# A change to a kernel

A Trainium2 kernel in Tile for eight cores. Each change is traced through the code before it is run; then its result is given, and at the end why.

## The inputs

From the reference program:

~~~python
kernel_name = 'mk_adj_resnorm_d2_adj_r2_60d248'
~~~

The reference program's inputs, by name, type and shape, before any split over the cores:

~~~text
x: bfloat16 [32, 256, 128]
adj: bfloat16 [32, 256, 256]
L0_gnn_w_se: bfloat16 [3, 128]
L0_gnn_b_se: bfloat16 [3]
L0_gnn_conv1_w: bfloat16 [128, 128, 1]
L0_gnn_bn1_g: bfloat16 [128]
L0_gnn_bn1_b: bfloat16 [128]
L0_gnn_bn1_m: bfloat16 [128]
L0_gnn_bn1_v: bfloat16 [128]
L0_gnn_conv2_w: bfloat16 [128, 128, 17]
L0_gnn_bn2_g: bfloat16 [128]
L0_gnn_bn2_b: bfloat16 [128]
L0_gnn_bn2_m: bfloat16 [128]
L0_gnn_bn2_v: bfloat16 [128]
L0_gnn_w_msg: bfloat16 [128, 128]
L0_gnn_b_msg: bfloat16 [128]
L0_gnn_w_ih: bfloat16 [384, 256]
L0_gnn_b_ih: bfloat16 [384]
L0_gnn_w_hh: bfloat16 [384, 128]
L0_gnn_b_hh: bfloat16 [384]
L1_gnn_eps: bfloat16 [1]
L1_gnn_W1: bfloat16 [128, 256]
L1_gnn_b1: bfloat16 [256]
L1_gnn_W2: bfloat16 [256, 128]
L1_gnn_b2: bfloat16 [128]
~~~

## The kernel

This version passes the check below. Lines that stand in the diff are not repeated here, as marked.

~~~python
import concourse.bass as bass
from concourse import mybir
from concourse.libnrt import (
    PhysicalAddress,
    get_dma_mask_from_physical,
    logical_to_physical_core_id,
)
ACT = mybir.ActivationFunctionType
ALU = mybir.AluOpType
# ... lines 10 to 16 stand in the diff
    return {
        "x": (R, None, None),
        "adj": (R, None, None),
        "L0_gnn_conv2_w": (R, None, None),
        "L0_gnn_bn2_g": (R,),
        "L0_gnn_bn2_b": (R,),
        "L0_gnn_bn2_m": (R,),
        "L0_gnn_bn2_v": (R,),
        "L0_gnn_w_ih": (R, None),
        "L0_gnn_w_hh": (R, None),
    }
def kernel(tc, ins, outs):
    nc = tc.nc
    out = outs[0]
    I = lambda n: ins[n][tuple(slice(None) for _ in ins[n].shape)]
    L0 = lambda n: I("L0_gnn_" + n)
    L1 = lambda n: I("L1_gnn_" + n)
    with (
        tc.sbuf_pool(name="const", bufs=1) as cp,
# ... lines 36 to 43 stand in the diff
        whhn = cp.tile([48, 128], BF, name="whhn")
        xt = cp.tile([128, 4, 2, 128], BF, name="xt")
        adjn = cp.tile([128, 4, 2, 256], BF, name="adjn")
        vb = cp.tile([128, 12], BF, name="vb")
        wseT = cp.tile([128, 3], BF, name="wseT")
        bseb = cp.tile([128, 3], BF, name="bseb")
        c1n = cp.tile([128, 128], BF, name="c1n")
        wmn = cp.tile([128, 128], BF, name="wmn")
        W1 = cp.tile([128, 256], BF, name="W1")
# ... lines 53 to 82 stand in the diff
        Gb = cp.tile([128, 3, 48], BF, name="Gb")
        GA = cp.tile([128, 18, 8, 16], BF, name="GA")
        GB = cp.tile([128, 3, 8, 48], BF, name="GB")
# ... lines 86 to 130 stand in the diff
            i3 = cc.remote_dma_broadcast_einops(GB[:], Gb[:], remote_sem=cc.sems[2], repeat="R p h f -> S p h R f")
# ... lines 132 to 209 stand in the diff
        xc = cp.tile([128, 4, 256], BF, name="xc")
# ... lines 211 to 344 stand in the diff
                for arm in tc.SwitchCoreId([mybir.EngineType.Pool], n=512):
                    r = arm.logical % 8
                    base = arm.logical - r
                    n4 = arm.node_id_4
                    phys = [logical_to_physical_core_id((base + k) % 128, n4, trn_type="TRN2") for k in range(8)]
                    masks = [get_dma_mask_from_physical(p, phys[0]) for p in phys]
                    if r == 0:
                        if c == 0:
                            cc.wait_entry_barrier(synchronizes=[every[:]])
                        cc.wait_inc(cc.sems[c], sum(m.bit_count() for m in masks[1:]), acquire=[every[:, c]])
# ... lines 355 to 360 stand in the diff
~~~

## The check

Each version is built for the chip and then run in the instruction-level simulator with its race detector on. The run must end, and the outputs must be finite and agree with the reference within bounds. A version can fail by a data race, a semaphore race, a deadlock, NaN or inf, wrong values, a read of memory that it has not written, or a refusal by the build. The simulator fills memory that was never written with NaN and refuses most reads of bytes that still belong to an earlier tile. Tile gives a tile its slot at its first write; tiles of one tag take their slots in the order in which the code first writes them, while other ready work may be reordered; a deadlock over slots is found when the kernel is built. The race detector takes semaphore waits and drains, with what follows from them, as order. Queue order serves between TensorE's matmuls and transposes, except in the row-tile case below; on another engine it does not order a compute instruction's write after an earlier compute instruction's read, whatever the distance. It also counts as data races, when nothing orders them, two engines on one PSUM bank and 32-partition quadrant, reads included; two matmuls from different row tiles of one tiling mode into one bank and quadrant; and two Pool instructions in which different Q7 cores both read or both write the same 16 partitions, the cores being counted from each operand's start partition. A wait on an engine's compute instruction covers its earlier compute instructions. Most reads of SBUF or PSUM bytes last written under another tensor's name are refused, padding included.

## Change 1, to the kernel above

~~~diff
--- before.py
+++ after.py
@@ -10,7 +10,6 @@
 BF = mybir.dt.bfloat16
 F32 = mybir.dt.float32
 EPS = 1e-5
-GROUPS = [[0, 1], [2, 3]]
 CHIP = [list(range(8))]
 def input_shard_spec():
     R = ("core_a", "core_b", "hbm")
@@ -36,8 +35,11 @@
         tc.sbuf_pool(name="work", bufs=2) as wp,
         tc.psum_pool(name="ps", bufs=8) as pp,
     ):
+        g, v, act, pe = nc.gpsimd, nc.vector, nc.scalar, nc.tensor
         def psum(shape, dt=F32):
             return pp.tile(shape, dt, tag="ps", name="ps")
+        def zero(eng, t, pat):
+            eng.memset(t[:].rearrange(pat).bitcast(F32), 0.0)
         w2n = cp.tile([16, 128 * 17], BF, name="w2n")
         bn2 = cp.tile([16, 4], BF, name="bn2")
         wihn = cp.tile([48, 256], BF, name="wihn")
@@ -53,30 +55,44 @@
         W2 = cp.tile([128, 2, 128], BF, name="W2")
         b2b = cp.tile([128, 128], BF, name="b2b")
         epsb = cp.tile([128, 1], BF, name="epsb")
-        bmz = cp.tile([128, 4, 128], BF, name="bmz")
+        bmz = cp.tile([128, 128], BF, name="bmz")
         e0 = cp.tile([128, 128], BF, name="e0")
-        nc.sync.dma_start(out=w2n[:], in_=L0("conv2_w").rearrange("o i k -> o (i k)"))
-        nc.sync.dma_start(out=xt[:], in_=I("x").rearrange("b (p t) d -> p b t d", t=2))
-        for j, n in enumerate(("bn2_v", "bn2_g", "bn2_m", "bn2_b")):
-            nc.scalar.dma_start(out=bn2[:, j : j + 1], in_=L0(n).rearrange("(p f) -> p f", f=1))
+        def col(n):
+            return n.rearrange("(p f) -> p f", f=1)
+        v.memset(bmz[:].bitcast(F32), 0.0)
+        xv = I("x").rearrange("b (p t) d -> p b t d", t=2)
+        av = I("adj").rearrange("b (p t) m -> p b t m", t=2)
+        nc.sync.dma_start(out=xt[:, 0:2], in_=xv[:, 0:2])
+        act.dma_start(out=bn2[:, 0:1], in_=col(L0("bn2_v")))
+        nc.sync.dma_start(out=xt[:, 2:4], in_=xv[:, 2:4])
+        act.dma_start(out=bn2[:, 1:2], in_=col(L0("bn2_g")))
+        nc.sync.dma_start(out=adjn[:, 0:2], in_=av[:, 0:2])
+        act.dma_start(out=w2n[:], in_=L0("conv2_w").rearrange("o i k -> o (i k)"))
+        act.dma_start(out=wseT[:], in_=L0("w_se").rearrange("k d -> d k"))
+        nc.sync.dma_start(out=vb[:, 0:1], in_=col(L0("bn1_v")))
+        g.dma_start(out=bseb[:], in_=L0("b_se").rearrange("(o k) -> o k", o=1).to_broadcast([128, 3]))
+        act.dma_start(out=c1n[:], in_=L0("conv1_w").rearrange("o i k -> o (i k)"))
+        nc.sync.dma_start(out=adjn[:, 2:4], in_=av[:, 2:4])
+        act.dma_start(out=wmn[:], in_=L0("w_msg"))
+        g.dma_start(out=vb[:, 1:2], in_=col(L0("bn1_g")))
+        nc.sync.dma_start(out=bn2[:, 2:3], in_=col(L0("bn2_m")))
+        nc.sync.dma_start(out=bn2[:, 3:4], in_=col(L0("bn2_b")))
+        g.dma_start(out=vb[:, 2:3], in_=col(L0("bn1_m")))
+        g.dma_start(out=vb[:, 3:4], in_=col(L0("bn1_b")))
+        g.dma_start(out=bmz[0:1, :], in_=L0("b_msg").rearrange("(o d) -> o d", o=1))
         nc.sync.dma_start(out=wihn[:], in_=L0("w_ih"))
         nc.sync.dma_start(out=whhn[:], in_=L0("w_hh"))
-        nc.sync.dma_start(out=wseT[:], in_=L0("w_se").rearrange("k d -> d k"))
-        nc.sync.dma_start(out=bseb[:], in_=L0("b_se").rearrange("(o k) -> o k", o=1).to_broadcast([128, 3]))
-        nc.sync.dma_start(out=adjn[:], in_=I("adj").rearrange("b (p t) m -> p b t m", t=2))
-        nc.scalar.dma_start(out=c1n[:], in_=L0("conv1_w").rearrange("o i k -> o (i k)"))
-        nc.scalar.dma_start(out=wmn[:], in_=L0("w_msg"))
-        for j, n in enumerate(("bn1_v", "bn1_g", "bn1_m", "bn1_b")):
-            nc.sync.dma_start(out=vb[:, j : j + 1], in_=L0(n).rearrange("(p f) -> p f", f=1))
         nc.sync.dma_start(out=vb[:, 4:7], in_=L0("b_ih").rearrange("(g p) -> p g", p=128))
         nc.sync.dma_start(out=vb[:, 7:10], in_=L0("b_hh").rearrange("(g p) -> p g", p=128))
-        nc.sync.dma_start(out=vb[:, 10:12], in_=L1("b1").rearrange("(g p) -> p g", p=128))
+        nc.sync.dma_start(out=epsb[:], in_=L1("eps").rearrange("(o d) -> o d", o=1).to_broadcast([128, 1]))
         nc.sync.dma_start(out=W1[:], in_=L1("W1"))
         nc.sync.dma_start(out=W2[:], in_=L1("W2").rearrange("(j p) d -> p j d", p=128))
+        nc.sync.dma_start(out=vb[:, 10:12], in_=L1("b1").rearrange("(g p) -> p g", p=128))
         nc.sync.dma_start(out=b2b[:], in_=L1("b2").rearrange("(o d) -> o d", o=1).to_broadcast([128, 128]))
-        nc.sync.dma_start(out=epsb[:], in_=L1("eps").rearrange("(o d) -> o d", o=1).to_broadcast([128, 1]))
         ident = cp.tile([128, 128], BF, name="ident")
-        ident4 = cp.tile([128, 128], BF, name="ident4")
+        half = cp.tile([128, 128], BF, name="half")
+        cen = cp.tile([128, 128], BF, name="cen")
+        ncen = cp.tile([128, 128], BF, name="ncen")
         nexp = cp.tile([128, 8], F32, name="nexp")
         fs = cp.tile([128, 2], F32, name="fs")
         Ga = cp.tile([128, 18, 16], BF, name="Ga")
@@ -86,45 +102,74 @@
         gtok = cp.tile([128, 8, 128], BF, name="gtok")
         hpad = cp.tile([128, 4, 272], BF, name="hpad")
         every = cp.tile([128, 4, 8, 256], BF, name="every")
-        g = nc.gpsimd
         g.memset(ident[:], 0.0)
         g.affine_select(out=ident[:], in_=ident[:], compare_op=ALU.not_equal, fill=1.0, base=0, pattern=[[-1, 128]], channel_multiplier=1)
-        g.memset(nexp[:], -0.5)
-        g.memset(Ga[:, 17, :], 0.0)
-        nc.vector.memset(gtok[:].rearrange("p a b -> p (a b)").bitcast(F32), 0.0)
-        nc.vector.memset(hpad[:].rearrange("p a b -> p (a b)").bitcast(F32), 0.0)
-        nc.vector.memset(bmz[:].rearrange("p a b -> p (a b)").bitcast(F32), 0.0)
+        v.memset(nexp[:], -0.5)
+        v.memset(Ga[:, 17, :], 0.0)
+        zero(v, gtok, "p a b -> p (a b)")
+        v.memset(hpad[:, :, 0:8], 0.0)
+        v.memset(hpad[:, :, 264:272], 0.0)
         g.memset(e0[:], 1.0)
         g.affine_select(out=e0[:], in_=e0[:], compare_op=ALU.is_equal, fill=0.0, base=0, pattern=[[0, 128]], channel_multiplier=1)
-        g.memset(fs[:, 0:1], 2.0)
-        g.memset(fs[:, 1:2], -1.0)
+        v.memset(fs[:, 0:1], 2.0)
+        v.memset(fs[:, 1:2], -1.0)
         g.affine_select(out=fs[:, 0:1], in_=fs[:, 0:1], compare_op=ALU.is_ge, fill=0.0, base=2, pattern=[[0, 1]], channel_multiplier=-1)
         g.affine_select(out=fs[:, 1:2], in_=fs[:, 1:2], compare_op=ALU.is_ge, fill=0.0, base=-3, pattern=[[0, 1]], channel_multiplier=1)
-        g.affine_select(out=fs[:, 1:2], in_=fs[:, 1:2], compare_op=ALU.is_ge, fill=0.0, base=4, pattern=[[0, 1]], channel_multiplier=-1)
-        nc.scalar.dma_start(out=bmz[0:1, :, :], in_=L0("b_msg").rearrange("(o a d) -> o a d", o=1, a=1).to_broadcast([1, 4, 128]))
-        nc.vector.tensor_scalar(ident4[:], ident[:], 4.0, None, op0=ALU.mult)
+        g.affine_select(out=fs[:, 1:2], in_=fs[:, 1:2], compare_op=ALU.is_ge, fill=0.0, base=8, pattern=[[0, 1]], channel_multiplier=-1)
         t2 = cp.tile([16, 4], F32, name="t2")
         dg = cp.tile([16, 16], BF, name="dg")
         bhl = cp.tile([16, 2], BF, name="bhl")
-        nc.vector.tensor_scalar(t2[:, 0:1], bn2[:, 0:1], EPS, None, op0=ALU.add)
+        v.tensor_scalar(t2[:, 0:1], bn2[:, 0:1], EPS, None, op0=ALU.add)
         g.tensor_tensor(out=t2[:, 1:2], in0=t2[:, 0:1], in1=nexp[0:16, 0:1], op=ALU.pow)
-        nc.vector.tensor_tensor(t2[:, 2:3], t2[:, 1:2], bn2[:, 1:2], op=ALU.mult)
-        nc.vector.tensor_scalar(dg[:], ident[0:16, 0:16], t2[:, 2:3], None, op0=ALU.mult)
-        nc.vector.tensor_tensor(t2[:, 3:4], t2[:, 2:3], bn2[:, 2:3], op=ALU.mult)
-        nc.vector.tensor_tensor(t2[:, 0:1], bn2[:, 3:4], t2[:, 3:4], op=ALU.subtract)
-        nc.vector.tensor_copy(bhl[:, 0:1], t2[:, 0:1])
-        nc.vector.tensor_tensor(bhl[:, 1:2], t2[:, 0:1], bhl[:, 0:1], op=ALU.subtract)
+        v.tensor_tensor(t2[:, 2:3], t2[:, 1:2], bn2[:, 1:2], op=ALU.mult)
+        v.tensor_scalar(dg[:], ident[0:16, 0:16], t2[:, 2:3], None, op0=ALU.mult)
+        v.tensor_tensor(t2[:, 3:4], t2[:, 2:3], bn2[:, 2:3], op=ALU.mult)
+        v.tensor_tensor(t2[:, 0:1], bn2[:, 3:4], t2[:, 3:4], op=ALU.subtract)
+        v.tensor_copy(bhl[:, 0:1], t2[:, 0:1])
+        v.tensor_tensor(bhl[:, 1:2], t2[:, 0:1], bhl[:, 0:1], op=ALU.subtract)
+        xT = cp.tile([128, 4, 256], BF, name="xT")
+        xTf = xT[:].rearrange("p a b -> p (a b)")
+        for h in range(2):
+            px = psum([128, 512], BF)
+            for i in range(4):
+                pe.transpose(px[:, i * 128 : i * 128 + 128], xt[:, 2 * h + i // 2, i % 2, :], ident[:])
+            if h == 0:
+                v.tensor_copy(xTf[:, 0:512], px[:])
+            else:
+                act.copy(xTf[:, 512:1024], px[:])
+        G = cp.tile([128, 8, 128], BF, name="G")
+        F = cp.tile([128, 8, 128], BF, name="F")
+        nsq = cp.tile([128, 8], F32, name="nsq")
+        s2 = cp.tile([128, 8, 3], F32, name="s2")
+        Gf = G[:].rearrange("p a b -> p (a b)")
+        Ff = F[:].rearrange("p a b -> p (a b)")
+        for h in range(2):
+            sl = slice(4 * h, 4 * h + 4)
+            pse = psum([128, 4, 3])
+            for i in range(4):
+                c = (4 * h + i) * 128
+                pe.matmul(pse[:, i, :], lhsT=xTf[:, c : c + 128], rhs=wseT[:], start=True, stop=True)
+            v.tensor_tensor(gtok[:, sl, 0:3], pse[:], bseb[:].unsqueeze(1).to_broadcast([128, 4, 3]), op=ALU.add)
+            v.tensor_tensor(s2[:, sl], gtok[:, sl, 0:3], gtok[:, sl, 0:3], op=ALU.mult)
+            v.tensor_tensor(gtok[:, sl, 3:6], gtok[:, sl, 0:3], gtok[:, sl, 0:3], op=ALU.mult)
+            v.tensor_tensor(gtok[:, sl, 6:9], s2[:, sl], gtok[:, sl, 3:6], op=ALU.subtract)
+            v.tensor_reduce(out=nsq[:, sl], in_=s2[:, sl], op=ALU.add, axis=mybir.AxisListType.X, negate=True)
+            pgt = psum([128, 512], BF)
+            for i in range(4):
+                pe.transpose(pgt[:, i * 128 : i * 128 + 128], gtok[:, 4 * h + i, :], ident[:])
+            v.tensor_copy(Gf[:, 512 * h : 512 * h + 512], pgt[:])
+            act.activation(Ff[:, 512 * h : 512 * h + 512], pgt[:], ACT.Identity, bias=fs[:, 1:2], scale=fs[:, 0:1])
         pg = psum([128, 512])
         w2v = w2n[:].rearrange("o (i k) -> o i k", k=17)
         for k in range(17):
-            nc.tensor.matmul(pg[:, k * 16 : k * 16 + 16], lhsT=w2v[:, :, k], rhs=dg[:], start=True, stop=True)
-        nc.tensor.matmul(pg[0:2, 272:288], lhsT=bhl[:], rhs=ident[0:16, 0:16], start=True, stop=True)
+            pe.matmul(pg[:, k * 16 : k * 16 + 16], lhsT=w2v[:, :, k], rhs=dg[:], start=True, stop=True)
+        pe.matmul(pg[0:2, 272:288], lhsT=bhl[:], rhs=ident[0:16, 0:16], start=True, stop=True)
         for h in range(2):
-            nc.tensor.matmul(pg[:, 288 + 48 * h : 336 + 48 * h], lhsT=wihn[:, 128 * h : 128 * h + 128], rhs=ident[0:48, 0:48], start=True, stop=True)
-        nc.tensor.matmul(pg[:, 384:432], lhsT=whhn[:], rhs=ident[0:48, 0:48], start=True, stop=True)
-        nc.vector.tensor_copy(Ga[:, 0:17, :].rearrange("p a b -> p (a b)"), pg[:, 0:272])
-        nc.vector.tensor_copy(Ga[0:2, 17, :], pg[0:2, 272:288])
-        nc.vector.tensor_copy(Gb[:].rearrange("p a b -> p (a b)"), pg[:, 288:432])
+            pe.matmul(pg[:, 288 + 48 * h : 336 + 48 * h], lhsT=wihn[:, 128 * h : 128 * h + 128], rhs=ident[0:48, 0:48], start=True, stop=True)
+        pe.matmul(pg[:, 384:432], lhsT=whhn[:], rhs=ident[0:48, 0:48], start=True, stop=True)
+        v.tensor_copy(Ga[:, 0:17, :].rearrange("p a b -> p (a b)"), pg[:, 0:272])
+        v.tensor_copy(Ga[0:2, 17, :], pg[0:2, 272:288])
+        v.tensor_copy(Gb[:].rearrange("p a b -> p (a b)"), pg[:, 288:432])
         with tc.collective(replica_groups=CHIP, shared_outs=[GA[:], GB[:]], sems=3) as cc:
             i1 = cc.remote_dma_broadcast_einops(GA[:, 0:9], Ga[:, 0:9], remote_sem=cc.sems[0], repeat="R p k o -> S p k R o")
             i2 = cc.remote_dma_broadcast_einops(GA[:, 9:18], Ga[:, 9:18], remote_sem=cc.sems[1], repeat="R p k o -> S p k R o")
@@ -132,78 +177,43 @@
             cc.wait_inc(cc.sems[0], i1, acquire=[GA[:, 0:9]])
             cc.wait_inc(cc.sems[1], i2, acquire=[GA[:, 9:18]])
             cc.wait_inc(cc.sems[2], i3, acquire=[GB[:]])
-        g.memset(every[:].rearrange("p a b c -> p (a b c)").bitcast(F32), 0.0)
-        vf = cp.tile([128, 12], F32, name="vf")
-        nc.vector.tensor_copy(vf[:], vb[:])
-        s1 = cp.tile([128, 4], F32, name="s1")
-        nc.vector.tensor_scalar(s1[:, 0:1], vf[:, 0:1], EPS, None, op0=ALU.add)
-        g.tensor_tensor(out=s1[:, 1:2], in0=s1[:, 0:1], in1=nexp[:, 0:1], op=ALU.pow)
-        sc1 = cp.tile([128, 2], F32, name="sc1")
-        nc.vector.tensor_tensor(sc1[:, 0:1], s1[:, 1:2], vf[:, 1:2], op=ALU.mult)
-        nc.vector.tensor_tensor(s1[:, 2:3], sc1[:, 0:1], vf[:, 2:3], op=ALU.mult)
-        nc.vector.tensor_tensor(sc1[:, 1:2], vf[:, 3:4], s1[:, 2:3], op=ALU.subtract)
-        hb = cp.tile([128, 2], F32, name="hb")
-        nc.vector.tensor_tensor(hb[:], vf[:, 4:6], vf[:, 7:9], op=ALU.add)
-        nc.vector.tensor_scalar(hb[:], hb[:], 0.5, None, op0=ALU.mult)
-        ep1 = cp.tile([128, 1], F32, name="ep1")
-        epsI = cp.tile([128, 128], BF, name="epsI")
-        nc.vector.tensor_scalar(ep1[:], epsb[:], 1.0, None, op0=ALU.add)
-        nc.vector.tensor_scalar(epsI[:], ident[:], ep1[:], None, op0=ALU.mult)
-        xT = cp.tile([128, 4, 256], BF, name="xT")
-        px = psum([128, 1024], BF)
-        for b in range(4):
-            for t in range(2):
-                c = (b * 2 + t) * 128
-                nc.tensor.transpose(px[:, c : c + 128], xt[:, b, t, :], ident[:])
-        xTf = xT[:].rearrange("p a b -> p (a b)")
-        nc.vector.tensor_copy(xTf[:, 0:512], px[:, 0:512])
-        nc.scalar.copy(xTf[:, 512:1024], px[:, 512:1024])
         c1T = cp.tile([128, 128], BF, name="c1T")
         wmT = cp.tile([128, 128], BF, name="wmT")
         pc = psum([128, 256], BF)
-        nc.tensor.transpose(pc[:, 0:128], c1n[:], ident[:])
-        nc.tensor.transpose(pc[:, 128:256], wmn[:], ident[:])
-        nc.vector.tensor_copy(c1T[:], pc[:, 0:128])
-        nc.vector.tensor_copy(wmT[:], pc[:, 128:256])
-        pse = psum([128, 8, 3])
-        for i in range(8):
-            nc.tensor.matmul(pse[:, i, :], lhsT=xTf[:, i * 128 : i * 128 + 128], rhs=wseT[:], start=True, stop=True)
-        nsq = cp.tile([128, 8], F32, name="nsq")
-        s2 = cp.tile([128, 8, 3], F32, name="s2")
-        nc.vector.tensor_tensor(gtok[:, :, 0:3], pse[:], bseb[:].unsqueeze(1).to_broadcast([128, 8, 3]), op=ALU.add)
-        nc.vector.tensor_tensor(s2[:], gtok[:, :, 0:3], gtok[:, :, 0:3], op=ALU.mult)
-        sq = cp.tile([128, 8], F32, name="sq")
-        nc.vector.tensor_reduce(out=sq[:], in_=s2[:], op=ALU.add, axis=mybir.AxisListType.X)
-        nc.vector.tensor_copy(gtok[:, :, 3], sq[:])
-        nc.vector.tensor_tensor(gtok[:, :, 4], sq[:], gtok[:, :, 3], op=ALU.subtract)
-        nc.vector.tensor_scalar(nsq[:], sq[:], -1.0, None, op0=ALU.mult)
-        G = cp.tile([128, 8, 128], BF, name="G")
-        F = cp.tile([128, 8, 128], BF, name="F")
-        pgt = psum([128, 1024], BF)
-        for i in range(8):
-            nc.tensor.transpose(pgt[:, i * 128 : i * 128 + 128], gtok[:, i, :], ident[:])
-        Gf = G[:].rearrange("p a b -> p (a b)")
-        Ff = F[:].rearrange("p a b -> p (a b)")
-        nc.vector.tensor_copy(Gf, pgt[:])
-        nc.vector.tensor_scalar(Ff, Gf, fs[:, 0:1], fs[:, 1:2], op0=ALU.mult, op1=ALU.add)
+        pe.transpose(pc[:, 0:128], c1n[:], ident[:])
+        pe.transpose(pc[:, 128:256], wmn[:], ident[:])
+        v.tensor_copy(c1T[:], pc[:, 0:128])
+        v.tensor_copy(wmT[:], pc[:, 128:256])
+        s1 = cp.tile([128, 4], F32, name="s1")
+        vf = cp.tile([128, 12], F32, name="vf")
+        v.tensor_scalar(s1[:, 0:1], vb[:, 0:1], EPS, None, op0=ALU.add)
+        g.tensor_tensor(out=s1[:, 1:2], in0=s1[:, 0:1], in1=nexp[:, 0:1], op=ALU.pow)
+        sc1 = cp.tile([128, 2], F32, name="sc1")
+        v.tensor_tensor(sc1[:, 0:1], s1[:, 1:2], vb[:, 1:2], op=ALU.mult)
+        v.tensor_tensor(s1[:, 2:3], sc1[:, 0:1], vb[:, 2:3], op=ALU.mult)
+        v.tensor_tensor(sc1[:, 1:2], vb[:, 3:4], s1[:, 2:3], op=ALU.subtract)
         adjT = cp.tile([128, 4, 2, 256], BF, name="adjT")
-        for h in range(2):
-            pa = psum([128, 1024], BF)
-            for bb in range(2):
-                b = 2 * h + bb
-                av = adjn[:, b].rearrange("p t (q u) -> p t u q", u=2)
-                for u in range(2):
-                    for t in range(2):
-                        c = ((bb * 2 + u) * 2 + t) * 128
-                        nc.tensor.transpose(pa[:, c : c + 128], av[:, t, u, :], ident[:])
-            dst = adjT[:, 2 * h : 2 * h + 2].rearrange("p a b c -> p (a b c)")
-            if h == 0:
-                nc.vector.tensor_copy(dst, pa[:])
+        for b in range(4):
+            pa = psum([128, 512], BF)
+            av = adjn[:, b].rearrange("p t (q u) -> p t u q", u=2)
+            for u in range(2):
+                for t in range(2):
+                    c = (u * 2 + t) * 128
+                    pe.transpose(pa[:, c : c + 128], av[:, t, u, :], ident[:])
+            dst = adjT[:, b].rearrange("p b c -> p (b c)")
+            if b % 2 == 0:
+                v.tensor_copy(dst, pa[:])
             else:
-                nc.scalar.copy(dst, pa[:])
+                act.copy(dst, pa[:])
+        hb = cp.tile([128, 2], F32, name="hb")
+        ep1 = cp.tile([128, 1], F32, name="ep1")
+        epsI = cp.tile([128, 128], BF, name="epsI")
+        W2c = cp.tile([128, 2, 128], BF, name="W2c")
+        b2c = cp.tile([128, 128], BF, name="b2c")
+        wm_ = cp.tile([128, 3], F32, name="wm_")
         bias2 = cp.tile([128, 1], F32, name="bias2")
         ones2 = cp.tile([2, 1], BF, name="ones2")
-        nc.vector.memset(ones2[:], 1.0)
+        v.memset(ones2[:], 1.0)
         A = cp.tile([128, 4, 2, 256], BF, name="A")
         msg = cp.tile([128, 4, 2, 128], BF, name="msg")
         xn = cp.tile([128, 4, 256], BF, name="xn")
@@ -211,134 +221,139 @@
         x1 = cp.tile([128, 4, 2, 128], BF, name="x1")
         x1b = cp.tile([128, 4, 2, 128], BF, name="x1b")
         hT = cp.tile([128, 4, 256], BF, name="hT")
-        h1 = cp.tile([128, 2, 4, 256], BF, name="h1")
+        h1 = cp.tile([128, 4, 2, 256], BF, name="h1")
         o = cp.tile([128, 4, 256], BF, name="o")
-        def stage_a(bs):
-            n = len(bs)
-            b0, b1 = bs[0], bs[-1] + 1
-            p1 = psum([128, n * 256])
-            nc.tensor.matmul(p1[:], lhsT=c1T[:], rhs=xT[:, b0:b1, :], start=True, stop=True)
-            nc.scalar.activation(
-                hpad[:, b0:b1, 8:264].rearrange("d b (p t) -> d b t p", t=2),
-                p1[:].rearrange("d (b t p) -> d b t p", b=n, t=2),
+        def stage_a(b):
+            p1 = psum([128, 256])
+            pe.matmul(p1[:], lhsT=c1T[:], rhs=xT[:, b, :], start=True, stop=True)
+            act.activation(
+                hpad[:, b, 8:264].rearrange("d (p t) -> d t p", t=2),
+                p1[:].rearrange("d (t p) -> d t p", t=2),
                 ACT.Relu, bias=sc1[:, 1:2], scale=sc1[:, 0:1])
-            for b in bs:
-                e = wp.tile([128, 2, 256], BF, name="e")
-                pd = psum([128, 2, 256])
-                for u in range(2):
-                    nc.tensor.matmul(pd[:, u, :], lhsT=F[:, b * 2 + u, :], rhs=G[:, b * 2 : b * 2 + 2, :], start=True, stop=True)
-                for u in range(2):
-                    nc.scalar.activation(e[:, u, :], pd[:, u, :], ACT.Exp, bias=nsq[:, b * 2 + u : b * 2 + u + 1], scale=1.0)
-                nc.vector.tensor_tensor(A[:, b], e[:], adjT[:, b], op=ALU.mult)
-                for u in range(2):
-                    dgn = adjT[:, b, u, u * 128 : u * 128 + 128]
-                    g.tensor_tensor(out=dgn, in0=dgn, in1=epsI[:], op=ALU.add)
-            pm = psum([128, n * 2, 128])
-            nc.tensor.matmul(pm[:], lhsT=e0[:], rhs=bmz[:, 0 : 2 * n, :], start=True, stop=False)
-            for j, b in enumerate(bs):
-                for t in range(2):
-                    nc.tensor.matmul(pm[:, j * 2 + t, :], lhsT=xT[:, b, t * 128 : t * 128 + 128], rhs=wmT[:], start=False, stop=(j == n - 1 and t == 1))
-            nc.vector.tensor_scalar(msg[:, b0:b1].rearrange("p a b c -> p (a b c)"), pm[:].rearrange("p a b -> p (a b)"), 0.0, None, op0=ALU.max)
-            pn = psum([128, n, 256])
-            for j, b in enumerate(bs):
-                for u in range(2):
-                    nc.tensor.matmul(pn[:, j, :], lhsT=msg[:, b, u, :], rhs=A[:, b, u, :], start=(u == 0), stop=(u == 1))
-            nc.vector.tensor_copy(xn[:, b0:b1, :], pn[:])
-        def stage_b(bs):
-            n = len(bs)
-            b0, b1 = bs[0], bs[-1] + 1
-            p2 = psum([128, n, 256])
-            nc.tensor.matmul(p2[:].rearrange("d b (p t) -> d b t p", t=2), lhsT=ident[:], rhs=xT[:, b0:b1, :].rearrange("d b (t p) -> d b t p", t=2), start=True, stop=False)
+            pm = psum([128, 2, 128])
+            pe.matmul(pm[:], lhsT=e0[:], rhs=bmz[:].unsqueeze(1).to_broadcast([128, 2, 128]), start=True, stop=False)
+            for t in range(2):
+                pe.matmul(pm[:, t, :], lhsT=xT[:, b, t * 128 : t * 128 + 128], rhs=wmT[:], start=False, stop=(t == 1))
+            v.tensor_scalar(msg[:, b].rearrange("p b c -> p (b c)"), pm[:].rearrange("p a b -> p (a b)"), 0.0, None, op0=ALU.max)
+            e = wp.tile([128, 2, 256], BF, name="e")
+            pd = psum([128, 2, 256])
+            for u in range(2):
+                pe.matmul(pd[:, u, :], lhsT=F[:, b * 2 + u, :], rhs=G[:, b * 2 : b * 2 + 2, :], start=True, stop=True)
+            for u in range(2):
+                act.activation(e[:, u, :], pd[:, u, :], ACT.Exp, bias=nsq[:, b * 2 + u : b * 2 + u + 1], scale=1.0)
+            v.tensor_tensor(A[:, b], e[:], adjT[:, b], op=ALU.mult)
+            for u in range(2):
+                dgn = adjT[:, b, u, u * 128 : u * 128 + 128]
+                g.tensor_tensor(out=dgn, in0=dgn, in1=epsI[:], op=ALU.add)
+            pn = psum([128, 256])
+            for u in range(2):
+                pe.matmul(pn[:], lhsT=msg[:, b, u, :], rhs=A[:, b, u, :], start=(u == 0), stop=(u == 1))
+            v.tensor_copy(xn[:, b, :], pn[:])
+        def stage_b(b):
+            p2 = psum([128, 256])
+            pe.matmul(p2[:].rearrange("d (p t) -> d t p", t=2), lhsT=ident[:], rhs=xT[:, b].rearrange("d (t p) -> d t p", t=2), start=True, stop=False)
             for k in range(17):
-                nc.tensor.matmul(p2[:], lhsT=GA[:, k].rearrange("p a b -> p (a b)"), rhs=hpad[:, b0:b1, k : k + 256], start=False, stop=(k == 16))
-            nc.scalar.activation(
-                xc[:, b0:b1, :].rearrange("d b (t p) -> d b t p", t=2),
-                p2[:].rearrange("d b (p t) -> d b t p", t=2),
+                pe.matmul(p2[:], lhsT=GA[:, k].rearrange("p a b -> p (a b)"), rhs=hpad[:, b, k : k + 256], start=False, stop=(k == 16))
+            act.activation(
+                xc[:, b, :].rearrange("d (t p) -> d t p", t=2),
+                p2[:].rearrange("d (p t) -> d t p", t=2),
                 ACT.Relu, bias=bias2[:], scale=1.0)
         wi0 = GB[:, 0].rearrange("p a b -> p (a b)")
         wi1 = GB[:, 1].rearrange("p a b -> p (a b)")
         wh = GB[:, 2].rearrange("p a b -> p (a b)")
-        def stage_c(bs):
-            n = len(bs)
-            b0, b1 = bs[0], bs[-1] + 1
-            w = n * 256
-            xg, xng, xcg = xT[:, b0:b1, :], xn[:, b0:b1, :], xc[:, b0:b1, :]
-            pr = psum([128, w])
-            ph = psum([128, w])
-            pz = psum([128, w])
-            pn = psum([128, w])
-            nc.tensor.matmul(ph[:], lhsT=wh[:, 256:384], rhs=xg, start=True, stop=True)
-            for p, q in ((pr, 0), (pn, 2), (pz, 1)):
-                sl = slice(128 * q, 128 * q + 128)
-                if q != 2:
-                    nc.tensor.matmul(p[:], lhsT=wh[:, sl], rhs=xg, start=True, stop=False)
-                nc.tensor.matmul(p[:], lhsT=wi1[:, sl], rhs=xng, start=(q == 2), stop=False)
-                nc.tensor.matmul(p[:], lhsT=wi0[:, sl], rhs=xcg, start=False, stop=(q != 2))
-            r = wp.tile([128, 512], BF, name="r")
-            nc.scalar.activation(r[:, :w], pr[:], ACT.Tanh, bias=hb[:, 0:1], scale=0.5)
-            nc.vector.tensor_scalar(r[:, :w], r[:, :w], 0.5, 0.5, op0=ALU.mult, op1=ALU.add)
-            rh = wp.tile([128, 512], BF, name="rh")
-            nc.vector.scalar_tensor_tensor(rh[:, :w], in0=ph[:], scalar=vf[:, 9:10], in1=r[:, :w], op0=ALU.add, op1=ALU.mult)
-            nc.tensor.matmul(pn[:], lhsT=ident[:], rhs=rh[:, :w], start=False, stop=True)
-            tz = wp.tile([128, 512], BF, name="tz")
-            nc.scalar.activation(tz[:, :w], pz[:], ACT.Tanh, bias=hb[:, 1:2], scale=0.5)
-            nn = wp.tile([128, 512], BF, name="nn")
-            nc.scalar.activation(nn[:, :w], pn[:], ACT.Tanh, bias=vf[:, 6:7], scale=1.0)
-            u = wp.tile([128, 512], BF, name="u")
-            nc.vector.tensor_tensor(u[:, :w], xg.rearrange("p a b -> p (a b)"), nn[:, :w], op=ALU.subtract)
-            ww = wp.tile([128, 512], BF, name="ww")
-            nc.vector.scalar_tensor_tensor(ww[:, :w], in0=tz[:, :w], scalar=-1.0, in1=u[:, :w], op0=ALU.add, op1=ALU.mult)
-            py = psum([128, n * 2, 128])
-            nc.tensor.matmul(py[:], lhsT=ident4[:], rhs=xt[:, b0:b1], start=True, stop=False)
-            for i in range(2 * n):
-                nc.tensor.matmul(py[:, i, :], lhsT=ww[:, i * 128 : i * 128 + 128], rhs=ident[:], start=False, stop=(i == 2 * n - 1))
-            ln(py, 2 * n, 4 * EPS, x1[:, b0:b1].rearrange("p a b c -> p (a b) c"))
-            g.tensor_tensor(out=x1b[:, b0:b1].rearrange("p a b c -> p (a b) c"), in0=x1[:, b0:b1].rearrange("p a b c -> p (a b) c"),
-                            in1=b2b[:].unsqueeze(1).to_broadcast([128, 2 * n, 128]), op=ALU.add)
-        def ln(py, m, eps, dst):
-            st = wp.tile([128, 4, 6], F32, name="st")
-            mv = wp.tile([128, 4, 2], F32, name="mv")
-            ve = wp.tile([128, 4], F32, name="ve")
-            rs = wp.tile([128, 4], F32, name="rs")
-            for i in range(m):
-                nc.vector.bn_stats(out=st[:, i, :], in_=py[:, i, :])
-                nc.vector.bn_aggr(out=mv[:, i, :], in_=st[:, i, :])
-            nc.vector.tensor_scalar(ve[:, :m], mv[:, :m, 1], eps, None, op0=ALU.add)
-            g.tensor_tensor(out=rs[:, :m], in0=ve[:, :m], in1=nexp[:, :m], op=ALU.pow)
-            for i in range(m):
-                nc.vector.tensor_scalar(dst[:, i, :], py[:, i, :], mv[:, i, 0:1], rs[:, i : i + 1], op0=ALU.subtract, op1=ALU.mult)
-        def stage_d(bs):
-            n = len(bs)
-            b0, b1 = bs[0], bs[-1] + 1
-            ph = psum([128, n, 256])
-            for j, b in enumerate(bs):
-                for u in range(2):
-                    nc.tensor.matmul(ph[:, j, :], lhsT=x1[:, b, u, :], rhs=adjT[:, b, u, :], start=(u == 0), stop=(u == 1))
-            nc.scalar.copy(hT[:, b0:b1, :], ph[:])
+        R, Z, N = slice(0, 128), slice(128, 256), slice(256, 384)
+        def rstd(py, eps):
+            st = wp.tile([128, 2, 6], F32, name="st")
+            mv = wp.tile([128, 2, 2], F32, name="mv")
+            ve = wp.tile([128, 2], F32, name="ve")
+            rs = wp.tile([128, 2], F32, name="rs")
+            for i in range(2):
+                v.bn_stats(out=st[:, i, :], in_=py[:, i, :])
+                v.bn_aggr(out=mv[:, i, :], in_=st[:, i, :])
+            v.tensor_scalar(ve[:], mv[:, :, 1], eps, None, op0=ALU.add)
+            g.tensor_tensor(out=rs[:], in0=ve[:], in1=nexp[:, 0:2], op=ALU.pow)
+            return rs
+        def stage_c(b):
+            xg, xng, xcg = xT[:, b, :], xn[:, b, :], xc[:, b, :]
+            prz = psum([128, 2, 256])
+            pnh = psum([128, 2, 256])
+            pe.matmul(pnh[:, 0, :], lhsT=wh[:, N], rhs=xg, start=True, stop=True)
+            hn = wp.tile([128, 256], BF, name="hn")
+            act.activation(hn[:], pnh[:, 0, :], ACT.Identity, bias=vf[:, 9:10], scale=1.0)
+            pe.matmul(prz[:, 0, :], lhsT=wh[:, R], rhs=xg, start=True, stop=False)
+            pe.matmul(prz[:, 0, :], lhsT=wi1[:, R], rhs=xng, start=False, stop=False)
+            pe.matmul(prz[:, 0, :], lhsT=wi0[:, R], rhs=xcg, start=False, stop=True)
+            tr = wp.tile([128, 256], BF, name="tr")
+            act.activation(tr[:], prz[:, 0, :], ACT.Tanh, bias=hb[:, 0:1], scale=0.5)
+            rh = wp.tile([128, 256], BF, name="rh")
+            v.scalar_tensor_tensor(rh[:], in0=tr[:], scalar=1.0, in1=hn[:], op0=ALU.add, op1=ALU.mult)
+            pe.matmul(prz[:, 1, :], lhsT=wh[:, Z], rhs=xg, start=True, stop=False)
+            pe.matmul(prz[:, 1, :], lhsT=wi1[:, Z], rhs=xng, start=False, stop=False)
+            pe.matmul(prz[:, 1, :], lhsT=wi0[:, Z], rhs=xcg, start=False, stop=True)
+            tz = wp.tile([128, 256], BF, name="tz")
+            act.activation(tz[:], prz[:, 1, :], ACT.Tanh, bias=hb[:, 1:2], scale=0.5)
+            pe.matmul(pnh[:, 1, :], lhsT=wi1[:, N], rhs=xng, start=True, stop=False)
+            pe.matmul(pnh[:, 1, :], lhsT=wi0[:, N], rhs=xcg, start=False, stop=False)
+            pe.matmul(pnh[:, 1, :], lhsT=half[:], rhs=rh[:], start=False, stop=True)
+            nn = wp.tile([128, 256], BF, name="nn")
+            act.activation(nn[:], pnh[:, 1, :], ACT.Tanh, bias=vf[:, 6:7], scale=1.0)
+            q = wp.tile([128, 256], BF, name="q")
+            v.scalar_tensor_tensor(q[:], in0=tz[:], scalar=3.0, in1=xg, op0=ALU.add, op1=ALU.mult)
+            t1 = wp.tile([128, 256], BF, name="t1")
+            v.tensor_scalar(t1[:], tz[:], -1.0, None, op0=ALU.add)
+            w = wp.tile([128, 256], BF, name="w")
+            v.tensor_tensor(w[:], t1[:], nn[:], op=ALU.mult)
+            py = psum([128, 2, 128])
+            for i in range(2):
+                pe.matmul(py[:, i, :], lhsT=q[:, i * 128 : i * 128 + 128], rhs=cen[:], start=True, stop=False)
+                pe.matmul(py[:, i, :], lhsT=w[:, i * 128 : i * 128 + 128], rhs=ncen[:], start=False, stop=True)
+            rs = rstd(py, 4 * EPS)
+            v.tensor_scalar(x1[:, b, 0, :], py[:, 0, :], rs[:, 0:1], None, op0=ALU.mult)
+            act.mul(x1[:, b, 1, :], py[:, 1, :], rs[:, 1:2])
+            g.tensor_tensor(out=x1b[:, b], in0=x1[:, b], in1=b2c[:].unsqueeze(1).to_broadcast([128, 2, 128]), op=ALU.add)
+        def stage_d(b):
+            ph = psum([128, 256])
+            for u in range(2):
+                pe.matmul(ph[:], lhsT=x1[:, b, u, :], rhs=adjT[:, b, u, :], start=(u == 0), stop=(u == 1))
+            act.copy(hT[:, b, :], ph[:])
+            p = psum([128, 2, 256])
             for q in range(2):
-                p = psum([128, n, 256])
-                nc.tensor.matmul(p[:], lhsT=W1[:, 128 * q : 128 * q + 128], rhs=hT[:, b0:b1, :], start=True, stop=True)
-                if q == 0:
-                    nc.scalar.activation(h1[:, q, b0:b1, :], p[:], ACT.Relu, bias=vf[:, 10:11], scale=1.0)
-                else:
-                    nc.vector.tensor_scalar(h1[:, q, b0:b1, :].rearrange("p a b -> p (a b)"), p[:].rearrange("p a b -> p (a b)"), vf[:, 11:12], 0.0, op0=ALU.add, op1=ALU.max)
-            po = psum([128, n * 2, 128])
-            nc.tensor.matmul(po[:], lhsT=ident[:], rhs=x1b[:, b0:b1], start=True, stop=False)
-            for j, b in enumerate(bs):
-                for t in range(2):
-                    for q in range(2):
-                        nc.tensor.matmul(po[:, j * 2 + t, :], lhsT=h1[:, q, b, t * 128 : t * 128 + 128], rhs=W2[:, q, :], start=False, stop=(j == n - 1 and t == 1 and q == 1))
-            ln(po, 2 * n, EPS, o[:, b0:b1, :].rearrange("p b (t d) -> p (b t) d", t=2))
-        for bs in GROUPS:
-            stage_a(bs)
+                pe.matmul(p[:, q, :], lhsT=W1[:, 128 * q : 128 * q + 128], rhs=hT[:, b, :], start=True, stop=True)
+            act.activation(h1[:, b, 0, :], p[:, 0, :], ACT.Relu, bias=vf[:, 10:11], scale=1.0)
+            v.tensor_scalar(h1[:, b, 1, :], p[:, 1, :], vf[:, 11:12], 0.0, op0=ALU.add, op1=ALU.max)
+            po = psum([128, 2, 128])
+            pe.matmul(po[:], lhsT=ident[:], rhs=x1b[:, b], start=True, stop=False)
+            for t in range(2):
+                for q in range(2):
+                    pe.matmul(po[:, t, :], lhsT=h1[:, b, q, t * 128 : t * 128 + 128], rhs=W2c[:, q, :], start=False, stop=(t == 1 and q == 1))
+            rs = rstd(po, EPS)
+            v.tensor_scalar(o[:, b, 0:128], po[:, 0, :], rs[:, 0:1], None, op0=ALU.mult)
+            act.mul(o[:, b, 128:256], po[:, 1, :], rs[:, 1:2])
+        v.tensor_scalar(ep1[:], epsb[:], 1.0, None, op0=ALU.add)
+        v.tensor_scalar(epsI[:], ident[:], ep1[:], None, op0=ALU.mult)
+        v.tensor_copy(vf[:], vb[:])
+        v.tensor_tensor(hb[:], vf[:, 4:6], vf[:, 7:9], op=ALU.add)
+        v.tensor_scalar(hb[:], hb[:], 0.5, None, op0=ALU.mult)
+        g.tensor_scalar(cen[:], ident[:], -1.0 / 128, None, op0=ALU.add)
+        g.tensor_scalar(ncen[:], cen[:], -1.0, None, op0=ALU.mult)
+        g.tensor_scalar(half[:], ident[:], 0.5, None, op0=ALU.mult)
+        for b in range(4):
+            stage_a(b)
+        for c in range(4):
+            g.memset(every[:, c].rearrange("p a b -> p (a b)").bitcast(F32), 0.0)
         pb = psum([128, 1])
-        nc.tensor.matmul(pb[:], lhsT=GA[0:2, 17].rearrange("p a b -> p (a b)"), rhs=ones2[:], start=True, stop=True)
-        nc.vector.tensor_copy(bias2[:], pb[:])
-        for bs in GROUPS:
-            stage_b(bs)
-            stage_c(bs)
-        for bs in GROUPS:
-            stage_d(bs)
+        pe.matmul(pb[:], lhsT=GA[0:2, 17].rearrange("p a b -> p (a b)"), rhs=ones2[:], start=True, stop=True)
+        v.tensor_copy(bias2[:], pb[:])
+        v.tensor_reduce(out=wm_[:, 0:2], in_=W2[:], op=ALU.add, axis=mybir.AxisListType.X)
+        v.tensor_reduce(out=wm_[:, 2:3], in_=b2b[:], op=ALU.add, axis=mybir.AxisListType.X)
+        v.tensor_scalar(wm_[:], wm_[:], 1.0 / 128, None, op0=ALU.mult)
+        for q in range(2):
+            v.tensor_scalar(W2c[:, q, :], W2[:, q, :], wm_[:, q : q + 1], None, op0=ALU.subtract)
+        v.tensor_scalar(b2c[:], b2b[:], wm_[:, 2:3], None, op0=ALU.subtract)
+        for b in range(4):
+            stage_b(b)
+            stage_c(b)
+            stage_d(b)
         ov = out.rearrange("(r b) (p t) d -> b p r (t d)", r=8, p=128)
         with tc.collective(replica_groups=CHIP, shared_outs=[every[:]], sems=4) as cc:
             for c in range(4):
@@ -355,6 +370,6 @@
                     else:
                         pa = PhysicalAddress.from_phys(phys[0])
                         cc.remote_dma(every[:, c, r, :], o[:, c, :], remote_sem=cc.sems[c], pid=pa.pnc, routing_id=pa.rid, dma_engine_mask=masks[r])
-        nc.scalar.dma_start(out=out[0:4].rearrange("b (p t) d -> p b (t d)", t=2), in_=o[:])
         for c in range(4):
+            act.dma_start(out=out[c].rearrange("(p t) d -> p (t d)", t=2), in_=o[:, c])
             nc.sync.dma_start(out=ov[c][:, 1:8, :], in_=every[:, c, 1:8, :])
~~~

### Trace

**Step 1. Hunks in order.**
- `GROUPS` goes; all stages run per batch `b`.
- Aliases `g, v, act, pe` and helper `zero` are added.
- `bmz` shrinks to [128,128]. Loads are split and moved among the sync, act and Pool queues.
- `ident4` goes; `half`, `cen`, `ncen` arrive.
- `hpad` is cleared only at 0:8 and 264:272. The `fs` bound becomes 8.
- `xT`, `gtok`, `G`, `F`, `nsq` move before the first collective and are built in halves.
- `vf`, `epsI`, `hb` move later; `W2c`, `b2c`, `wm_` are new.
- `h1` becomes [128,4,2,256]; `stage_a` to `stage_d` are rewritten; `ln` becomes `rstd`.
- `every` is cleared per `c` after `stage_a`; the output DMA goes out per `c`.

**Step 2. Removed and shadowed names.** `GROUPS` and `ident4` have no use left. `av` is first the DRAM view, and both adjacency DMAs are emitted before it is rebound to an `adjn` view. `R, Z, N` are slices inside `kernel`; the `R` in the shard spec is local to another function. The helpers called late (`stage_a(b)` onward) use `g`, `v`, `act`, `pe`, `G`, `F`, none of which is rebound.

**Step 3. `bmz` and `hpad`.** Does `bmz` hold stale bytes? `v.memset(bmz[:].bitcast(F32), 0.0)` covers 256 bytes per partition, then `g.dma_start(out=bmz[0:1, :]...)` overwrites row 0, and Tile orders the two writes. `e0` keeps ones only on partition 0, so the broadcast operand adds `b_msg` to both halves of `pm`. For `hpad`, the convolution reads `k : k + 256`: k=0 reads 0:256, k=8 reads 8:264, k=16 reads 16:272. Relu writes 8:264 and the memsets the two edges, so 272 columns are written.

**Step 4. Distance features.** Are the nine rows consistent? `gtok` 0:3 holds e, 3:6 the bf16 square, 6:9 its residue. `fs[:, 0:1]` is 2 where 2-p ≥ 0. `fs[:, 1:2]` is -1 where p-3 ≥ 0 and 8-p ≥ 0. Thus F is 2e on rows 0–2, -1 on rows 3–8 (G times zero plus -1), and zero above. F·G gives 2e_m·e_n minus |e_n|², and `nsq`, reduced with `negate=True`, supplies -|e_m|². Half 0 fills tokens 0–3, half 1 tokens 4–7, at `Gf` 0:512 and 512:1024. `zero(v, gtok, ...)` fills columns 9 and up first. `pgt` is read by both `v` and `act` in one bank; Tile serializes two engines on one bank of a tensor, and bf16 reads of PSUM are legal.

**Step 5. Transposes.** For h=0, i=0..3 takes `xt[:, 0,0]`, `[0,1]`, `[1,0]`, `[1,1]`; h=1 takes batches 2 and 3. They land at columns (2b+t)*128, as before. `adjT` keeps c=(u*2+t)*128 within each b. Unit-step bf16 runs of 128 columns are even and aligned, which suits the two-slots-per-word writes of a PE transpose.

**Step 6. PSUM groups sharing a bank.** The Trainium skill's PSUM page states that `first_mm` clears the written bits of the whole 2 KiB bank on the quadrants touched, so a second open group would destroy the first. `prz` is 2×256×4 = 2048 bytes, one bank. The R group ends with `stop=True`, then `act.activation(tr[:], prz[:, 0, :]...)` reads it, and only then comes Z's `start=True`. The read precedes Z's write in program order and shares its bank, so Z's start waits for the read, which waits for R's last matmul. `pnh` behaves alike, with `hn` read between.

`py` has no reader between: q0 start, w0, q1 start, w1. Could q1 pass w0, since q is ready before w? Two TensorE instructions on one bank of one tensor keep queue order under Tile, and the code order closes group 0 before q1. Data of group 0 stays when q1 clears bits, and nothing adds to it later. `po` opens once over [128,2,128] and only accumulates. `p2` opens through a strided view whose two runs name all 256 columns, so all bits are set before k=0 accumulates.

**Step 7. Slots.** Tag `ps` has 8 banks. In `stage_c` the first writes are `pnh`, `prz`, `py`. `pnh`'s last matmul needs `rh`, hence `prz`, the very next first write; earlier tiles finish without later ones. At most two mutually needed tiles exist, so no cycle. The `wp` tags have two slots each: for b=0 `rs` is written in c then d; for b=1 the third `rs` waits for the b=0 `stage_c` uses, which depend on nothing later. The same holds for b=3.

**Step 8. GRU algebra.** Old: 4x + (tz-1)(x-n). New q-w = (tz+3)x - (tz-1)n, the same. `half` times (tr+1)·hn gives r·(h_n+b). `cen` = I - 1/128 has entries 127/128 and -1/128, exact in bf16, and is symmetric, so the product both transposes and centers over d. `ncen` supplies the minus. `4 * EPS` matches the doubled scale. Roundings of `q` and `hn` to bf16 are new, but of the size of the existing bf16 tiles.

**Step 9. Second norm without mean.** `rstd(po, EPS)` drops the subtraction. `x1` has mean near zero, `b2c` subtracts its mean, and `W2c` subtracts each row's mean over d, so `po` has mean near zero apart from bf16 rounding. Does `wm_` exist in time? `wm_[:, 0:2]` and `[:, 2:3]` are reduced, scaled by 1/128, then used, all before `stage_b(0)`. Outputs are float32, so no low-precision sum.

**Step 10. Operands.** `act.mul(x1[:, b, 1, :], py[:, 1, :], rs[:, 1:2])` passes a [128,1] scale; the ScalarE page states that scale may be a per-partition pointer operand. Whether the `mul` wrapper takes an AP, the Trainium skill does not say. VectorE instructions have at most one PSUM tensor. Pool operands (`cen`, `ve`, `x1b`, `dgn`) all lie in SBUF and start at partition 0.

**Step 11. `adjT` order.** A reads `adjT[:, b]` before Pool adds `epsI` to the diagonal; `epsI` is written before `stage_a(0)`. `stage_d` reads the sum. Tile orders all three through the tile's accesses.

**Step 12. Exit.** `every[:, c]` for c=0..3 clears 4096 bytes each, all before `shared_outs=[every[:]]`; the entry wait `synchronizes=[every[:]]` stands at c=0. The wait counts on `cc.sems[c]` are unchanged. `out[c]` is row r=0 of `ov[c]`, and the sync DMA writes r=1..7, so DRAM ranges are disjoint. `o[:, c]` holds (t d), matching the destination view. Lines 355–360 are partly unseen, but no deleted name is needed in the shown rest.

**Step 13. Forecast.** No fault was followed to a failure. The riskiest new access is `prz[:, 1, :]` with `start=True` in the bank of R; R's `stop=True` comes before it and closes R's group. The remaining doubts are the AP given to `act.mul` and the added bf16 roundings. The version is expected to pass.

Verdict before the run: it passes the check (chance of passing: 82 in 100).

### Result

The version passed the check.

## Why change 1 passed

A near version read memory that it had not written, or went out of bounds:

~~~text
concourse.bass_interp.WorkerFailure: Worker process crashed during simulation: 1 (exit code 1), 3 (exit code 1), 4 (exit code 1), 8 (exit code 1)
Worker 1 raised RuntimeError: Attempt to read data for sbuf tensor epsI_315 (id: 52) accessed memory that's uninitialized
(The other workers' errors are in this exception's `raised`, and on stderr.)
~~~

From that version to this one:

~~~diff
--- before.py
+++ after.py
@@ -330,15 +330,14 @@
             v.tensor_scalar(o[:, b, 0:128], po[:, 0, :], rs[:, 0:1], None, op0=ALU.mult)
             act.mul(o[:, b, 128:256], po[:, 1, :], rs[:, 1:2])
+        v.tensor_scalar(ep1[:], epsb[:], 1.0, None, op0=ALU.add)
+        v.tensor_scalar(epsI[:], ident[:], ep1[:], None, op0=ALU.mult)
+        v.tensor_copy(vf[:], vb[:])
+        v.tensor_tensor(hb[:], vf[:, 4:6], vf[:, 7:9], op=ALU.add)
+        v.tensor_scalar(hb[:], hb[:], 0.5, None, op0=ALU.mult)
+        g.tensor_scalar(cen[:], ident[:], -1.0 / 128, None, op0=ALU.add)
+        g.tensor_scalar(ncen[:], cen[:], -1.0, None, op0=ALU.mult)
+        g.tensor_scalar(half[:], ident[:], 0.5, None, op0=ALU.mult)
         for b in range(4):
             stage_a(b)
-            if b == 0:
-                v.tensor_scalar(ep1[:], epsb[:], 1.0, None, op0=ALU.add)
-                v.tensor_scalar(epsI[:], ident[:], ep1[:], None, op0=ALU.mult)
-                v.tensor_copy(vf[:], vb[:])
-                v.tensor_tensor(hb[:], vf[:, 4:6], vf[:, 7:9], op=ALU.add)
-                v.tensor_scalar(hb[:], hb[:], 0.5, None, op0=ALU.mult)
-                g.tensor_scalar(cen[:], ident[:], -1.0 / 128, None, op0=ALU.add)
-                g.tensor_scalar(ncen[:], cen[:], -1.0, None, op0=ALU.mult)
-                g.tensor_scalar(half[:], ident[:], 0.5, None, op0=ALU.mult)
         for c in range(4):
             g.memset(every[:, c].rearrange("p a b -> p (a b)").bitcast(F32), 0.0)
~~~

For most reads, the bytes that are read of a tile need to be written before that read in code order. The easiest place to break that here is `epsI`, which this change moved. Its only printed reader is `g.tensor_tensor(out=dgn, in0=dgn, in1=epsI[:], op=ALU.add)` in `stage_a`, so `stage_a(0)` already needs it. This version puts `v.tensor_scalar(epsI[:], ident[:], ep1[:], None, op0=ALU.mult)` before `for b in range(4):`. Tile then orders the Pool read after that write.

The near version had the same line under `if b == 0:` after `stage_a(b)`. The first trip's reads then preceded any write in the code. Tile tracks the dependence from code order, so it had no earlier write to wait for. The message names `epsI_315` as uninitialized, but not the reading instruction; as the `dgn` add is the only printed reader and the write stands in the code before batches 1 to 3, it is the add of batch 0. The rule comes from the check's text and the message. `vf`, `hb`, `cen`, `ncen` and `half` moved with it, but outside the moved lines, which read `vf`, `hb` and `cen` after writing them, they are first read in `stage_c`, so their place after `stage_a(0)` would not by itself have been early.

The other tight place, two groups in one bank of `prz`, holds because R's `stop=True` stands before the second `start=True`.

On a chip. No chip run of this version is shown, and a pass in the simulator leaves that open.

The trace in hindsight. The forecast was right. Step 11 decided it: "`epsI` is written before `stage_a(0)`" is the fact the near version lacks. Step 12 is false in "Lines 355–360 are partly unseen": the last hunk's old side prints all six lines from `else:` to the final `nc.sync.dma_start`. The pass settles step 10's doubt whether `act.mul` takes `rs[:, 1:2]`, and step 13's on the added bf16 roundings, for this check's inputs. Step 13 named `prz` as the riskiest access; the near run shows `epsI` to be one where a small move fails. The other numbers recount as given.

To carry over. When constant setup is moved around an unrolled Python loop, check for each tile that its write stands in the code before the first trip that reads it, helper bodies included.
